# A change to a kernel

A Trainium2 kernel in raw Bass. Each change is traced through the code before it is run; then its result is given, and at the end why.

## The inputs

From the reference program:

~~~python
kernel_name = 'mk_metaformer_d1_conv_nchw256_r2_008c9d'
~~~

The reference program's inputs, by name, type and shape:

~~~text
x: float32 [4, 128, 32, 32]
L0_conv_qkv_cmp_w: float32 [128, 384]
L0_conv_qkv_cmp_b: float32 [384]
L0_conv_qkv_slc_w: float32 [128, 384]
L0_conv_qkv_slc_b: float32 [384]
L0_conv_cmpk_w1: float32 [2048, 256]
L0_conv_cmpk_b1: float32 [256]
L0_conv_cmpk_w2: float32 [256, 128]
L0_conv_cmpk_b2: float32 [128]
L0_conv_cmpv_w1: float32 [2048, 256]
L0_conv_cmpv_b1: float32 [256]
L0_conv_cmpv_w2: float32 [256, 128]
L0_conv_cmpv_b2: float32 [128]
L0_conv_pos_embed: float32 [1, 16, 128]
L0_conv_win_qkv_w: float32 [128, 384]
L0_conv_win_qkv_b: float32 [384]
L0_conv_win_proj_w: float32 [128, 128]
L0_conv_win_proj_b: float32 [128]
L0_conv_win_bias_table: float32 [169, 4]
L0_conv_proj_cmp_w: float32 [128, 128]
L0_conv_proj_cmp_b: float32 [128]
L0_conv_proj_slc_w: float32 [128, 128]
L0_conv_proj_slc_b: float32 [128]
L0_conv_gate_w1: float32 [128, 32]
L0_conv_gate_b1: float32 [32]
L0_conv_gate_w2: float32 [32, 3]
L0_conv_gate_b2: float32 [3]
L0_ffn_Wr: float32 [128, 8]
L0_ffn_br: float32 [8]
L0_ffn_ln_g: float32 [8, 128]
L0_ffn_ln_b: float32 [8, 128]
L0_ffn_W1: float32 [8, 128, 512]
L0_ffn_b1: float32 [8, 512]
L0_ffn_W2: float32 [8, 512, 128]
L0_ffn_b2: float32 [8, 128]
~~~

## The kernel

This version passes the check below. Parts that the changes do not touch are left out, as marked.

~~~python
import concourse.bass as bass
from concourse import mybir
import itertools
from contextlib import ExitStack
F32 = mybir.dt.float32
U32 = mybir.dt.uint32
ALU = mybir.AluOpType
ACT = mybir.ActivationFunctionType
AX = mybir.AxisListType
B, C, H, W = 4, 128, 32, 32
# ... lines 11 to 16 stand in the diff
NPOS = KS * KS
NBH = (H - KS) // 2 + 1
NB = NBH * NBH
M0, M1 = 128, NB - 128
# ... lines 21 to 26 left out
NQ = 4
# ... lines 28 to 40 left out
NRING = 3
PSLOT = 6
O_LAG = 6
# ... lines 44 to 52 left out
NTILE = [2 * len(g) * N // 128 + E - 1 for g in BATCH]
# ... lines 54 to 62 left out
TSTEP = 24
# ... lines 64 to 92 left out
ROW_GB, ROW_BR = ROW_STEP + TSTEP, ROW_STEP + TSTEP + 3
ROW_BASE1 = ROW_BR + E
NROW = ROW_BASE1 + E
def psum_plan():
    plan, uses = {}, [0] * 8
    def put(bank, name):
        plan[name] = (bank, uses[bank])
        uses[bank] += 1
    def around(banks):
        turn = itertools.cycle(banks)
        def fill(*names):
            for name in names:
                put(next(turn), name)
        return fill
    def scores(s, t, b):
        for i in range(HEADS):
            put(i, f"S{s}{t}{i}@{b}")
    def turned(s, t, b):
        for k in range(2):
            put(4 + k, f"T{s}{t}{'ab'[k]}@{b}")
# ... lines 113 to 124 stand in the diff
                scores("c", t + 1, b)
            extra(*compressed_extras(b, t))
            if t >= NT + 1:
                put(0, f"SW{t - NT - 1}@{b}")
        extra = around((4, 5, 6, 7))
        if h < B:
            put(3, f"mk@{h}")
# ... lines 132 to 195 left out
    return ([f"fh{k}"] if 0 <= k - H_LAG < NALL else []) + [f"fx{k}"]
def compressed_extras(b, t):
# ... lines 198 to 207 stand in the diff
        names += [f"{n}@{prev}" for n in before_it.get(t, ())]
        names += [f"{n}@{b}" for n in late_head.get(t, ())]
    return names + [f"{n}@{b}" for n in own.get(t, ())]
# ... lines 211 to 220 left out
def build(nc, x, wqkv_c, wqkv_s, wqkv_w, w1k, w1v, w2k, w2v, gate_w1, gate_w2, projs, wr, fw1, fw2, fb1,
          fgb, fb2, bias_tab, cols_d, rows_d, ident_d, bias_d, before_d, pad_d, xs_d, z_d, t_d, out):
    plan, fills = psum_plan()
    with ExitStack() as ctx:
# ... lines 225 to 231 left out
        w1_sb = sb("w1_sb", [128, E * WPK])
# ... lines 233 to 238 left out
        gw2_sb = sb("gw2_sb", [128, NQ * 3])
# ... lines 240 to 242 left out
        before = sb("before", [128, 128])
# ... lines 244 to 246 left out
        rows = sb("rows", [128, NROW])
# ... lines 248 to 250 left out
        def col(name, p0=0, p1=128):
            return cols[p0:p1, COL[name]:COL[name] + 1]
        x_sb = sb("x_sb", [128, N])
# ... lines 254 to 270 left out
        hk = sb("hk", [128, 2, NB])
        hv = sb("hv", [128, 2, NB])
        r_gh = sb("r_gh", [128, N])
        gh = r_gh
# ... lines 275 to 277 left out
        b1k = sb("b1k", [128, 2])
# ... lines 279 to 287 left out
        PT = R[:, 0:2 * HEADS * PSLOT * 128].rearrange("p (a h n) -> p a h n", a=2, h=HEADS)
# ... lines 289 to 304 left out
        g_cmp, g_win = wx_room[:, 0:N], wx_room[:, N:2 * N]
# ... lines 306 to 339 left out
        mv = sb("mv", [128, NT, 2])
# ... lines 341 to 345 left out
        ge = sb("ge", [128, NT, 3])
# ... lines 347 to 378 left out
        w2_in, win_in, tail_in, ffn_in = sem("w2_in"), sem("win_in"), sem("tail_in"), sem("ffn_in")
# ... lines 380 to 384 left out
        xwin_ready = sem("xwin_ready")
# ... lines 386 to 394 left out
        xt_ready, xn_ready = sem("xt_ready"), sem("xn_ready")
# ... lines 396 to 409 left out
        def bank(name):
            k = plan[name][0]
            return ps[:, 512 * k:512 * k + 512]
        def filled(name):
            k, n = plan[name]
            return bank_full[k], n + 1
        def copied(name):
            k, n = plan[name]
            return bank_read[k], n + 2
        def full_sem(name):
            return bank_full[plan[name][0]]
        def read_sem(name):
            return bank_read[plan[name][0]]
# ... lines 423 to 439 left out
        def _(sp):
            sp.dma_start(x_sb[:, :], x[0, :, :]).then_inc(x_in, 16)
            sp.dma_start(ident[:, :], ident_d).then_inc(const_in, 16)
            sp.dma_start(cols[:, :], cols_d).then_inc(const_in, 16)
            sp.dma_start(rows[:, :], rows_d[0, :].partition_broadcast(128)).then_inc(const_in, 16)
# ... lines 445 to 451 left out
            sp.dma_start(w1k_sb, w1k.rearrange("(c s) n -> c s n", s=NPOS)).then_inc(wk_in, 16)
            sp.dma_start(w1v_sb, w1v.rearrange("(c s) n -> c s n", s=NPOS)).then_inc(wv_in, 16)
# ... lines 454 to 464 left out
            sp.dma_start(x_sb[:, :], x[1, :, :]).then_inc(x_in, 16)
            for b in range(B):
                if b + 2 < B:
                    sp.wait_ge(*filled(f"xt1@{b + 1}"))
                    sp.dma_start(x_sb[:, :], x[b + 2, :, :]).then_inc(x_in, 16)
# ... lines 470 to 472 left out
                for i in range(SEL_SP):
                    idx = sp.value_load(topc[0:1, i:i + 1], min_val=0, max_val=NBLK - 1)
# ... lines 475 to 481 stand in the diff
                                     fw2[:, C * c:C * c + C, :].rearrange("e p n -> p e n")).then_inc(ffn_in, 16)
                    sp.dma_start(fw_sb[:, :, O_B1:O_B1 + HC], fb1).then_inc(ffn_in, 16)
# ... lines 484 to 540 left out
        def _(pool):
# ... lines 542 to 545 left out
            gp.memset(gw2_sb[:, :], 0.0).then_inc(zeroed, 1)
# ... lines 547 to 549 left out
            for q in range(NQ):
                pool.dma_start(gw2_sb[GH * q:GH * q + GH, 3 * q:3 * q + 3], gate_w2).then_inc(win_in, 16)
# ... lines 552 to 554 left out
            def second_inverse_root(k, b):
                inverse_root(k)
                pool.wait_ge(rstd_ready, k + 1)
                gp.tensor_tensor(var2[:, 0, :], rstd[:, :], mv[:, :, 1], ALU.mult).then_inc(rstd2_step, 1)
# ... lines 559 to 561 left out
                gp.tensor_scalar(var2[:, 0, :], var2[:, 1, :], EPS_T, None, ALU.add).then_inc(rstd2_step, 1)
                pool.wait_ge(rstd2_step, 4 * b + 3)
                gp.tensor_tensor(rstd2[:, :], var2[:, 0, :], minus_half[:, :], ALU.pow).then_inc(rstd2_step, 1)
            def windows_of_image(h):
                pool.wait_ge(*copied(f"xh0@{h}"))
                pool.wait_ge(*copied(f"xh1@{h}"))
                if h > 0:
                    pool.wait_ge(*filled(f"vw{NVW - 1}@{h - 1}"))
                    pool.wait_ge(*filled(f"qw{len(WPARTS) - 1}@{h - 1}"))
# ... lines 571 to 665 left out
        def _(act):
            sc = nc.scalar
            def copy_out(name, dst, src=None, bias=None, scale=1.0):
# ... lines 669 to 674 left out
                ins.then_inc(read_sem(name), 1)
            def image_by_tokens(h, i):
                copy_out(f"xt{i}@{h}", x_tok[h % 2][:, 4 * i:4 * i + 4, :].rearrange("p t c -> p (t c)"))
# ... lines 678 to 685 left out
            def router_input(b, i):
                copy_out(f"tt{i}@{b}", xtT[:, 512 * i:512 * i + 512])
            def window_queries(b, i):
                dst, n = wparts(qwT, i)
                copy_out(f"qw{i}@{b}", dst, bank(f"qw{i}@{b}")[:, 0:n], bias=col("bq_w"))
            def window_values(b, g):
# ... lines 692 to 698 left out
                last.then_inc(read_sem(name), 1)
            def window_keys(h, i):
                name = f"kw{i}@{h}"
                act.wait_ge(*filled(name))
                for k, (mask, bias) in enumerate((("even", "bk_we"), ("odd", "bk_wo"))):
                    dst, n = wparts(kbdw[:, k, :], i)
                    last = sc.activation(dst, bank(name)[:, 0:n], ACT.Identity, bias=col(bias), scale=col(mask))
# ... lines 706 to 716 stand in the diff
                    last = sc.activation(hk[:, a, :], hk[:, a, :], ACT.Gelu, bias=b1k[:, a:a + 1])
                last.then_inc(hk_ready, 1)
            def gate_hidden(h):
                name = f"gh@{h}"
# ... lines 721 to 727 stand in the diff
                    if h % 2 == 0:
                        act.wait_ge(max_ready, 2 * (b * 2 * NT + (NT if s == "s" else 0) + t) + h // 2 + 1)
                    name = f"S{s}{t}{h}@{b}"
                    total = Z[:, t % NRING, h:h + 1] if s == "c" else Zs[:, t, h:h + 1]
                    sc.activation(Pb[t % NRING][:, h, 0:m], bank(name)[:, 0:m], ACT.Exp,
                                  bias=nmx[:, t % NRING, h:h + 1], accum_out=total).then_inc(read_sem(name), 1)
            def second_chunk(b, s, t, m1):
                name = f"T{s}{t}b@{b}"
                act.wait_ge(*filled(name))
                dst = PT[0:m1, 1, :, 128 * (t % PSLOT):128 * (t % PSLOT) + 128]
                src = bank(name)[0:m1, :].rearrange("p (h n) -> p h n", h=HEADS)
                if s == "c":
                    sc.activation(dst, src, ACT.Copy, accum_out=impacc[0:m1, 1, t:t + 1]).then_inc(read_sem(name), 1)
                else:
                    sc.activation(dst, src, ACT.Copy).then_inc(read_sem(name), 1)
            def second_pay(b):
                act.wait_ge(xn_ready, b + 1)
                sc.activation(pay[:, 1, :, 0:C], pay[:, 0, :, 0:C], ACT.Copy).then_inc(pay2_ready, 1)
            def second_weight(b):
                act.wait_ge(ldif_ready, b + 1)
                sc.activation(ldif[:, 1, :], ldif[:, 0, :], ACT.Exp).then_inc(lexp_ready, 1)
            def opening():
# ... lines 750 to 757 left out
                    queries(f"qc{i}@0", qT, i, 0)
# ... lines 759 to 768 stand in the diff
            def gates_by_rows(b):
                name = f"gb@{b}"
# ... lines 771 to 773 left out
            def compressed_tiles(b):
                h, prev = b + 1, b - 1
                for t in range(NT + F_LAG):
                    if t < NT:
                        exps(b, "c", t, NB)
                    if 0 <= t - C_LAG < NT:
                        second_chunk(b, "c", t - C_LAG, M1)
# ... lines 781 to 788 stand in the diff
                        for i in range(2):
                            router_input(prev, i)
                    if t == 3:
                        if h < B:
                            for i in range(2):
                                image_by_tokens(h, i)
                        if prev >= 0:
                            second_pay(prev)
# ... lines 797 to 806 stand in the diff
                            for i in range(2):
# ... lines 808 to 822 stand in the diff
                    if t == 10:
                        window_values(b, 2)
                        window_values(b, 3)
                        gates_by_channels(b, "gw", g_win)
            def window_stage(b):
                h = b + 1
                for g in range(NGRP + OW_LAG):
# ... lines 830 to 836 left out
                    if 0 <= g - PW_LAG < NGRP:
                        for p in pairs_of(g - PW_LAG):
# ... lines 839 to 841 left out
                            sc.activation(ptw[0:WTOK, p % 4, :, 0:np_],
                                          bank(name)[0:WTOK, :].rearrange("p (h n) -> p h n", h=HEADS)[:, :, 0:np_],
                                          ACT.Copy).then_inc(read_sem(name), 1)
            def selected_tiles(b):
                h = b + 1
                for t in range(NT + F_LAG):
# ... lines 848 to 853 left out
                    if t == O_LAG:
# ... lines 855 to 861 stand in the diff
                    if t == NT + 1 and h < B:
# ... lines 863 to 881 left out
            def expert_step(k):
# ... lines 883 to 890 left out
                for c in range(HC):
                    last = sc.activation(hT(n)[:, 128 * c:128 * c + 128], bank(f"fh{k}")[:, C * c:C * c + C], ACT.Gelu,
                                         bias=wx(n)[:, O_B1 + c:O_B1 + c + 1])
                last.then_inc(read_sem(f"fh{k}"), 1)
# ... lines 895 to 923 left out
        def _(dve):
# ... lines 925 to 943 left out
            def row_variances(eps):
# ... lines 945 to 948 left out
                ve.tensor_scalar(vpe[:, :], mv[:, :, 1], eps, None, ALU.add).then_inc(var_ready, 1)
# ... lines 950 to 956 left out
            def window_keys(h, i):
                name = f"kw{i}@{h}"
                dve.wait_ge(*filled(name))
                for k, mask in enumerate(("even", "odd")):
# ... lines 961 to 973 stand in the diff
            def gates(h):
                dve.wait_ge(gate_exp_ready, h + 1)
                link(ve.tensor_scalar(ge[:, :, :], ge[:, :, :], 1.0, None, ALU.add))
                ve.reciprocal(gtok[:, :, :], ge[:, :, :]).then_inc(gates_ready, 1)
                dve.wait_ge(gates_ready, h + 1)
# ... lines 979 to 986 left out
            def branch_output(b, s, i):
                name, scale = f"O{s}{i}@{b}", f"{'gc' if s == 'c' else 'zs'}{i}@{b}"
                dst, by = (ocT, g_cmp) if s == "c" else (osT, z_slc)
                dve.wait_ge(*copied(scale))
                dve.wait_ge(*filled(name))
                ve.tensor_tensor(dst[:, 512 * i:512 * i + 512], bank(name), by[:, 512 * i:512 * i + 512], ALU.mult)\
                  .then_inc(read_sem(name), 1)
# ... lines 994 to 1007 left out
            def first_chunk(b, s, t):
                name = f"T{s}{t}a@{b}"
                dve.wait_ge(*filled(name))
                dst = PT[:, 0, :, 128 * (t % PSLOT):128 * (t % PSLOT) + 128]
                src = bank(name).rearrange("p (h n) -> p h n", h=HEADS)
                if s == "c":
                    ve.tensor_scalar(dst, src, 1.0, None, ALU.mult, ALU.add,
                                     accum_out=impacc[:, 0, t:t + 1]).then_inc(read_sem(name), 1)
                else:
                    ve.tensor_copy(dst, src).then_inc(read_sem(name), 1)
            def window_scores(b, g):
# ... lines 1019 to 1022 left out
                ve.scalar_tensor_tensor(
# ... lines 1024 to 1026 left out
                    op0=ALU.mult, op1=ALU.add).then_inc(read_sem(f"SW{g}@{b}"), 1)
# ... lines 1028 to 1038 left out
            def window_outputs(b, q):
# ... lines 1040 to 1049 left out
                last.then_inc(read_sem(name), 1)
            def top_blocks(b):
                name = f"imp@{b}"
                dve.wait_ge(*filled(name))
                ve.tensor_copy(imprun[0:1, 0, :], bank(name)[0:1, 0:NB]).then_inc(read_sem(name), 1)
# ... lines 1055 to 1086 left out
            def selected_values(b):
                flip(b, 1, "bv_s")
                ve.scalar_tensor_tensor(
                    out=vselT[:, :].rearrange("p (k i) -> p k i", i=NPOS), in0=kflip[:, :, 1, :],
                    scalar=col("m1"), in1=khalf[:, :, :], op0=ALU.mult, op1=ALU.add).then_inc(vselT_ready, 1)
            def image_half(b, j):
# ... lines 1093 to 1096 left out
                ve.tensor_tensor(t_tok[:, q, :].rearrange("p t c -> p (t c)"), bank(name),
                                 x_tok[b % 2][:, q, :].rearrange("p t c -> p (t c)"), ALU.add)\
                  .then_inc(read_sem(name), 1)
                dve.wait_ge(*copied(name))
                row_sums(t_tok, range(HT * j, HT * j + HT), t_ready if j and b + 1 < B else None)
            def router_logits(b):
                name = f"rt@{b}"
                dve.wait_ge(*filled(name))
                ve.tensor_tensor(lg[:, :, :], bank(name)[:, 0:NT * E].rearrange("p (t e) -> p t e", e=E),
                                 rows[:, ROW_BR:ROW_BR + E].unsqueeze(1).to_broadcast([128, NT, E]), ALU.add)\
                  .then_inc(read_sem(name), 1)
# ... lines 1108 to 1126 left out
            def router_counts(b):
# ... lines 1128 to 1136 left out
                ve.tensor_scalar(dest[:, :], dest[:, :], float(N), None, ALU.add).then_inc(dest_ready, 1)
            def ranks(b):
# ... lines 1139 to 1148 left out
                last.then_inc(read_sem(name), 1)
# ... lines 1150 to 1156 left out
            def payload(b):
                dve.wait_ge(xt_ready, b * 2 + 2)
# ... lines 1159 to 1164 left out
            def opening():
                for i in range(2):
                    dve.wait_ge(*copied(f"xt{i}@0"))
# ... lines 1168 to 1170 left out
                for i in range(2):
                    name = f"vc{i}@0"
                    dve.wait_ge(*filled(name))
                    ve.tensor_scalar(vcT[:, 16 * i:16 * i + 16, :].rearrange("p r c -> p (r c)"), bank(name),
                                     col("bv_c"), None, ALU.add).then_inc(read_sem(name), 1)
                window_keys(0, 0)
                window_keys(0, 2)
                dve.wait_ge(*filled("pb"))
                ve.tensor_copy(pos_rows, bank("pb")[:, 0:2 * C]).then_inc(read_sem("pb"), 1)
# ... lines 1180 to 1187 stand in the diff
                    if t < NT:
                        maxima(b, "c", t, NB)
                    if 1 <= t <= NT:
                        divide(b, t - 1)
                    if 0 <= t - C_LAG < NT:
# ... lines 1193 to 1205 stand in the diff
                            dve.wait_ge(*copied(f"xt{i}@{h}"))
                        row_sums(x_tok[h % 2])
# ... lines 1208 to 1211 left out
                    if t == 5 and h < B:
                        if prev >= 0:
                            dve.wait_ge(*filled(f"tt1@{prev}"))
# ... lines 1215 to 1220 stand in the diff
                        branch_output(b, "c", 0)
                    if t == 7 and prev >= 0:
# ... lines 1223 to 1229 left out
            def window_stage(b):
# ... lines 1231 to 1233 left out
                ve.tensor_reduce(impcol[0:M1, 1:2], impacc[0:M1, 1, :], AX.X, ALU.add).then_inc(impcol_ready, 1)
# ... lines 1235 to 1279 left out
            def step(ins):
# ... lines 1281 to 1294 left out
            def table_columns(q):
# ... lines 1296 to 1304 left out
                ve.tensor_tensor(tab[0:m, 1:2], tabf[0:m, 1:2], first, ALU.add).then_inc(tab_columns, 1)
            def table_rows(q):
                m, at_ = NTILE[q], NTILE[0] * q
# ... lines 1308 to 1312 left out
            def expert_step(k):
# ... lines 1314 to 1326 left out
                last.then_inc(read_sem(name), 1)
# ... lines 1328 to 1333 left out
            def result(b, halves):
                k = b % 2
                total = zz[k][0]
                for j in halves:
# ... lines 1338 to 1341 left out
                    ve.tensor_tensor(total[:, q], total[:, q], zz[k][1][:, q], ALU.add).then_inc(sum_half, 1)
                    dve.wait_ge(sum_half, 2 * b + j + 1)
                    ve.tensor_tensor(total[:, q], total[:, q], t_all[b][:, q], ALU.add).then_inc(sum_ready, 1)
# ... lines 1345 to 1392 left out
        def _(pe):
            mm, tr = nc.tensor.matmul, nc.tensor.transpose
            claimed = [0] * 8
            def claim(name):
                k, n = plan[name]
                assert n == claimed[k], (name, n, claimed[k])
                claimed[k] += 1
                pe.wait_ge(bank_read[k], n + 1)
            def transposes(name, srcs, k, m):
                claim(name)
                for j, src in enumerate(srcs):
                    last = tr(bank(name)[0:m, k * j:k * j + k], src, ident[0:k, 0:k])
                last.then_inc(full_sem(name), 1)
            def project(name, weights, rhs, n):
                claim(name)
# ... lines 1408 to 1417 stand in the diff
                    transposes(f"xh{i}@{h}", [xhat_tok[:, 4 * i + j, :] for j in range(4)], 128, 128)
            def block_projection(h, name, k):
# ... lines 1420 to 1422 left out
            def slc_queries(h):
                for i in range(2):
                    project(f"qs{i}@{h}", qkvs_sb[:, 0:C], pixels(i), 512)
            def gate_hidden(h):
# ... lines 1427 to 1431 left out
                last.then_inc(full_sem(name), 1)
            def window_projection(b, name, k, i):
                w0, nw = WPARTS[i]
                project(f"{name}{i}@{b}", qkvw_sb[:, C * k:C * k + C], xwin[:, w0:w0 + nw, 0:WTOK], nw * WTOK)
            def window_values(b, g):
# ... lines 1437 to 1442 left out
                last.then_inc(full_sem(name), 1)
            def key_layer(h, steps_):
                for step in steps_:
                    a, s = divmod(step, NPOS)
                    if step == 0:
                        for i in range(2):
                            pe.wait_ge(*copied(f"kc{i}@{h}"))
                        claim(f"mk@{h}")
                    r, c = divmod(s, KS)
                    last = mm(bank(f"mk@{h}")[:, NB * a:NB * a + NB], w1k_sb[:, s, C * a:C * a + C],
                              kcT[:, r:r + 2 * NBH - 1:2, c:c + 2 * NBH - 1:2],
                              start=(s == 0), stop=(s == NPOS - 1))
                    if step == 2 * NPOS - 1:
                        last.then_inc(full_sem(f"mk@{h}"), 1)
# ... lines 1457 to 1472 stand in the diff
                else:
                    pe.wait_ge(*copied(f"mk@{h}"))
                name = f"k2@{h}"
                claim(name)
# ... lines 1477 to 1492 stand in the diff
                        last = mm(bank(name)[0:m, C * i:C * i + C], hv[:, a, M0 * i:M0 * i + m], w2v_sb[:, a, :],
                                  start=(a == 0), stop=(a == 1))
                last.then_inc(full_sem(name), 1)
            def scores(b, s, t, m):
                q = qT if s == "c" else qTs
                for h in range(HEADS):
                    claim(f"S{s}{t}{h}@{b}")
                pe.nop(nofuse=True)
                for h in range(HEADS):
                    name, p0 = f"S{s}{t}{h}@{b}", HD * h
                    mm(bank(name)[:, 0:m], q[p0:p0 + HD, 128 * t:128 * t + 128], kbd[p0:p0 + HD, 0:m],
                       start=True, stop=True).then_inc(full_sem(name), 1)
            def first_scores(h):
                pe.wait_ge(*copied(f"qc1@{h}"))
                pe.wait_ge(*copied(f"k2@{h}"))
# ... lines 1508 to 1516 left out
            def branch_output(b, s, i, chunks):
# ... lines 1518 to 1529 left out
                last.then_inc(full_sem(name), 1)
            def window_scores(b, g):
# ... lines 1532 to 1535 left out
                for i, p in enumerate(pairs_of(g)):
                    for j, w in enumerate(windows_of(p)):
                        for k in range(2):
# ... lines 1539 to 1542 left out
                            if i == len(pairs_of(g)) - 1 and j == len(windows_of(p)) - 1:
                                last.then_inc(wscore_half if k else full_sem(f"SW{g}@{b}"), 1)
            def window_turns(b, q):
                pe.wait_ge(wprob_ready, b * NGRP + q + 1)
                for i, p in enumerate(pairs_of(q)):
# ... lines 1548 to 1555 left out
                    last.then_inc(full_sem(name), 1)
            def window_outputs(b, q):
# ... lines 1558 to 1567 left out
                last.then_inc(full_sem(name), 1)
            def gates_by_channels(b, which, i):
                pe.wait_ge(gates_ready, b + 1)
                for j in range(2):
                    transposes(f"{which}{j}@{b}", [gtok[:, HT * j + t, i:i + 1].to_broadcast([128, 128]) for t in range(HT)], 128, 128)
# ... lines 1573 to 1577 left out
            def two_branches_by_tokens(b, j):
                if j == 0:
                    pe.wait_ge(*copied(f"gb@{b}"))
# ... lines 1581 to 1585 left out
                for t in range(HT):
                    for i, src in ((0, ocT), (2, owT)):
                        mm(bank(f"pj{j}@{b}")[:, C * t:C * t + C], src[:, 128 * (HT * j + t):128 * (HT * j + t) + 128],
                           proj_sb[:, i, :], start=False, stop=False)
            def third_branch_by_tokens(b, j):
                pe.wait_ge(*copied(f"Os{j}@{b}"))
                for t in range(HT):
# ... lines 1593 to 1602 stand in the diff
                name = f"rt@{b}"
                claim(name)
                pe.nop(nofuse=True)
                for t in range(NT):
                    last = mm(bank(name)[:, E * t:E * t + E], xtT[:, 128 * t:128 * t + 128], wr_sb[:, :],
                              start=True, stop=True)
                last.then_inc(full_sem(name), 1)
            def ranks(b):
                pe.wait_ge(picks_ready, b + 1)
                name = f"rk@{b}"
                claim(name)
                mm(bank(name)[:, 0:NT * E], before[:, :], picks[:, :, :], start=True, stop=False)
                last = mm(bank(name)[:, 0:NT * E], ones[:, :], cum[:, 0:NT, :], start=False, stop=True)
                if last_of_batch(b):
# ... lines 1617 to 1623 stand in the diff
                block_projection(0, "vc", 2)
                block_projection(0, "qc", 0)
                pe.wait_ge(win_in, 16 * (1 + NQ))
                gate_hidden(0)
                pe.wait_ge(xwin_ready, 1)
                for i in range(len(WPARTS)):
                    window_projection(0, "kw", 1, i)
                pe.wait_ge(wk_in, 16)
                claim("pb")
                for i in range(NPOS // 4):
                    for j in range(4):
                        s = 4 * i + j
                        last = mm(bank("pb")[32 * j:32 * j + 32, 0:2 * C], cols[:, COL_POS + s:COL_POS + s + 32],
                                  w1k_sb[:, s, :], start=(i == 0), stop=(i == NPOS // 4 - 1))
                last.then_inc(full_sem("pb"), 1)
                key_layer(0, range(2 * NPOS))
                pe.wait_ge(*copied("pb"))
                claim("pc")
                for a in range(2):
                    last = mm(bank("pc")[:, a:a + 1], pos_rows[:, C * a:C * a + C], col("quads"),
# ... lines 1644 to 1653 stand in the diff
                h, prev = b + 1, b - 1
                for t in range(NT + F_LAG):
                    if 0 <= t - T_LAG < NT:
                        turned_probabilities(b, "c", t - T_LAG, (M0, M1))
# ... lines 1658 to 1698 stand in the diff
                        if prev >= 0:
                            ranks(prev)
                    if t == 10:
                        window_values(b, 2)
                        window_values(b, 3)
                        gates_by_channels(b, "gw", 2)
                    if t + 1 < NT:
                        scores(b, "c", t + 1, NB)
                    if t >= NT + 1:
                        if t == NT + 1:
                            for i in range(len(WPARTS)):
                                pe.wait_ge(*copied(f"qw{i}@{b}"))
                                pe.wait_ge(*copied(f"kw{i}@{b}"))
                            pe.nop(nofuse=True)
                        window_scores(b, t - NT - 1)
            def window_stage(b):
# ... lines 1715 to 1721 left out
                mm(bank(name)[0:1, M0:NB], impcol[0:M1, 1:2], ident[0:M1, 0:M1], start=True, stop=True)\
                    .then_inc(full_sem(name), 1)
                branch_output(b, "c", 1, (M0, M1))
                for g in range(W_EARLY, NGRP + OW_LAG):
# ... lines 1726 to 1741 left out
                    if g == SEL_STEP:
# ... lines 1743 to 1750 left out
                        last.then_inc(full_sem(name), 1)
            def selected_tiles(b):
                h = b + 1
                for t in range(NT + F_LAG):
# ... lines 1755 to 1761 stand in the diff
                        pe.wait_ge(vselT_ready, b + 1)
                        transposes(f"vt@{b}", [vselT[:, 128 * a:128 * a + 128] for a in range(2)], 128, 128)
                    if t == O_LAG + 1:
# ... lines 1765 to 1789 left out
            def table_rows(q):
# ... lines 1791 to 1796 left out
                last.then_inc(full_sem(f"tb{q}"), 1)
            def expert_step(k):
                n = k - H_LAG
                if 0 <= n < NALL:
# ... lines 1801 to 1807 left out
                    last.then_inc(full_sem(f"fh{k}"), 1)
# ... lines 1809 to 1826 left out
                last.then_inc(full_sem(name), 1)
# ... lines 1828 to 1831 left out
            def last_seam_and_experts(b):
                two_branches_by_tokens(b, 1)
                branch_output(b, "s", 1, (128, 128))
                expert_step(STEP_OS)
# ... lines 1836 to 1842 stand in the diff
                        ranks(b)
# ... lines 1844 to 1860 left out
def kernel(**inputs):
# ... lines 1862 to 1866 left out
    def put(name, v):
        v = v.reshape(-1)
        cols[:v.size, COL[name]] = v
# ... lines 1870 to 1873 left out
    for s, k in (("c", "cmp"), ("s", "slc"), ("w", "win")):
        bias = p[f"qkv_{k}_b" if s != "w" else "win_qkv_b"]
# ... lines 1876 to 1891 left out
    put("gate_b1", np.tile(p["gate_b1"], NQ))
# ... lines 1893 to 1902 left out
    rows = np.zeros((1, NROW), np.float32)
# ... lines 1904 to 1910 left out
    biases = np.zeros((HT, 3, HT, C), np.float32)
# ... lines 1912 to 1940 left out
~~~

## The check

Each version is built for the chip and then run in the instruction-level simulator with its race detector on. The run must end, and the outputs must be finite and agree with the reference within bounds. A version can fail by a data race, a semaphore race, a deadlock, NaN or inf, wrong values, a read of memory that it has not written, or a refusal by the build. The simulator fills memory that was never written with NaN and refuses most reads of bytes that still belong to an earlier tile. The race detector takes semaphore waits and drains, with what follows from them, as order. Queue order serves between TensorE's matmuls and transposes, except in the row-tile case below; on another engine it does not order a compute instruction's write after an earlier compute instruction's read, whatever the distance. It also counts as data races, when nothing orders them, two engines on one PSUM bank and 32-partition quadrant, reads included; two matmuls from different row tiles of one tiling mode into one bank and quadrant; and two Pool instructions in which different Q7 cores both read or both write the same 16 partitions, the cores being counted from each operand's start partition. A wait on an engine's compute instruction covers its earlier compute instructions. Most reads of SBUF or PSUM bytes last written under another tensor's name are refused, padding included.

## Change 1, to the kernel above

~~~diff
--- before.py
+++ after.py
@@ -11,6 +11,7 @@
 N = H * W
 NT = N // 128
 HT = NT // 2
+MW_SLOTS = 4
 HEADS, HD = 4, 32
 SCALE = HD ** -0.5
 KS = 4
@@ -113,12 +114,16 @@
     late = around((6, 0, 1, 2, 3, 7, 4, 5))
     every = around(range(8))
     every(*(f"{n}@0" for n in ("xt0", "xt1", "xh0", "xh1", "kc0", "kc1", "vc0", "vc1", "qc0", "qc1", "gh",
-                               "kw0", "kw1", "kw2")), "pb", "mk@0", "pc", "mv@0", "k2@0", "gv@0")
+                               "kw0", "kw1", "kw2")), "pb", "mk@0", "pc", "mv@0", "k2@0")
     scores("c", 0, 0)
     for b in range(B):
         h = b + 1
-        extra = around((6, 7))
+        put(6, f"mw@{b}")
         for t in range(NT + F_LAG):
+            if t == 0:
+                extra = around((7,))
+            if t == MW_SLOTS:
+                extra = around((7, 6))
             if 0 <= t - T_LAG < NT:
                 turned("c", t - T_LAG, b)
             if t + 1 < NT:
@@ -198,10 +203,10 @@
     h, prev = b + 1, b - 1
     following = {3: ("xt0", "xt1"), 6: ("xh0", "xh1"), 8: ("kc0", "kc1"), 9: ("vc0", "vc1")}
     before_it = {2: ("tt0", "tt1"), 3: ("rt",), 9: ("rk",)}
-    late_head = {0: ("gv", "kw0"), 1: ("kw1",), 4: ("kw2",)}
-    own = {1: ("vw0",), 4: ("gc0", "gc1"), 5: ("qs0", "qs1", "qw0"), 6: ("qw1",), 7: ("vw1", "qw2"),
-           8: ("gb",), 10: ("vw2", "vw3", "gw0", "gw1")}
-    names = [f"Oc0@{b}"] if t == O_LAG + 1 else []
+    late_head = {0: ("kw0",), 1: ("kw1",), 4: ("kw2",)}
+    own = {1: ("vw0",), 4: ("qs0", "qs1"), 5: ("gv", "qw0"), 6: ("gc0", "gc1"), 7: ("vw1", "qw1"),
+           8: ("gb", "qw2"), 10: ("vw2", "vw3", "gw0", "gw1")}
+    names = [f"Oc0@{b}"] if t == O_LAG + 1 else [f"gg@{b}"] if t == 0 else []
     if h < B:
         names += [f"{n}@{h}" for n in following.get(t, ())]
     if prev >= 0:
@@ -475,7 +480,7 @@
                     sp.dma_start(xg[:, i, :], xblk[:, bass.ds(idx, 1), :].rearrange("p a s -> p (a s)")).then_inc(xg_in, 16)
                 if b + 2 == B:
                     sp.wait_ge(*copied(f"mk@{b + 1}"))
-                    sp.wait_ge(*copied(f"mv@{b + 1}"))
+                    sp.wait_ge(*copied(f"mw@{b + 1}"))
                     sp.dma_start(fw_sb[:, :, 0:HF], fw1.rearrange("e p n -> p e n")).then_inc(ffn_in, 16)
                     for c in range(HC):
                         sp.dma_start(fw_sb[:, :, W1X + C * c:W1X + C * c + C],
@@ -706,11 +711,16 @@
                 last.then_inc(read_sem(name), 1)
             def key_blocks(h):
                 copy_out(f"k2@{h}", kbd[:, 0:NB], bank(f"k2@{h}")[:, 0:NB], bias=col("b2k"))
-            def hidden_from_bank(name, dst, biases):
+            def hidden_keys_from_bank(h):
+                name = f"mk@{h}"
                 act.wait_ge(*filled(name))
                 for a in range(2):
-                    last = sc.activation(dst[:, a, :], bank(name)[:, NB * a:NB * a + NB], ACT.Gelu, bias=biases[a])
+                    last = sc.activation(hk[:, a, :], bank(name)[:, NB * a:NB * a + NB], ACT.Gelu, bias=b1k[:, a:a + 1])
                 last.then_inc(read_sem(name), 1)
+            def hidden_values(h, a):
+                name = f"{('mv', 'mw')[a]}@{h}"
+                act.wait_ge(*filled(name))
+                sc.activation(hv[:, a, :], bank(name)[:, 0:NB], ACT.Gelu, bias=col(f"b1v{a}")).then_inc(read_sem(name), 1)
             def hidden_keys_in_place(h):
                 act.wait_ge(*copied(f"mk@{h}"))
                 for a in range(2):
@@ -721,7 +731,7 @@
                 act.wait_ge(*filled(name))
                 sc.activation(gh[:, 0:QTOK], bank(name)[:, 0:QTOK], ACT.Gelu, bias=col("gate_b1")).then_inc(read_sem(name), 1)
             def gate_exp(h):
-                act.wait_ge(*copied(f"gv@{h}"))
+                act.wait_ge(*copied(f"gg@{h}"))
                 sc.activation(ge[:, :, :], ge[:, :, :], ACT.Exp, scale=-1.0).then_inc(gate_exp_ready, 1)
             def exps(b, s, t, m):
                 for h in range(HEADS):
@@ -759,10 +769,9 @@
                 gate_hidden(0)
                 window_keys(0, 1)
                 act.wait_ge(*copied("pc"))
-                hidden_from_bank("mk@0", hk, [b1k[:, a:a + 1] for a in range(2)])
-                hidden_from_bank("mv@0", hv, [col(f"b1v{a}") for a in range(2)])
+                hidden_keys_from_bank(0)
+                hidden_values(0, 0)
                 key_blocks(0)
-                gate_exp(0)
             def gates_by_channels(b, which, dst):
                 for i in range(2):
                     copy_out(f"{which}{i}@{b}", dst[:, 512 * i:512 * i + 512])
@@ -781,8 +790,8 @@
                     if t == 0 and prev >= 0:
                         window_keys(b, 0)
                     if t == 1:
+                        gate_exp(b)
                         if prev >= 0:
-                            gate_exp(b)
                             window_keys(b, 1)
                         window_values(b, 0)
                     if t == 2 and prev >= 0:
@@ -797,10 +806,10 @@
                     if t == 4:
                         if prev >= 0:
                             window_keys(b, 2)
-                        gates_by_channels(b, "gc", g_cmp)
-                    if t == 5:
+                        hidden_values(b, 1)
                         for i in range(2):
                             queries(f"qs{i}@{b}", qTs, i, 1)
+                    if t == 5:
                         window_queries(b, 0)
                     if t == 6:
                         if h < B:
@@ -808,15 +817,16 @@
                                 pixels(h, i)
                         if prev >= 0:
                             second_weight(prev)
-                        window_queries(b, 1)
+                        gates_by_channels(b, "gc", g_cmp)
                     if t == 7:
                         window_values(b, 1)
-                        window_queries(b, 2)
+                        window_queries(b, 1)
                     if t == 8:
                         if h < B:
                             for i in range(2):
                                 block_keys(h, i)
                         gates_by_rows(b)
+                        window_queries(b, 2)
                     if t == 9 and h < B:
                         for i in range(2):
                             block_values(h, i)
@@ -855,7 +865,7 @@
                         selected_scales(b, 0)
                     if t == NT and h < B:
                         hidden_keys_in_place(h)
-                        hidden_from_bank(f"mv@{h}", hv, [col(f"b1v{a}") for a in range(2)])
+                        hidden_values(h, 0)
                         gate_hidden(h)
                     if t == NT + 1:
                         selected_scales(b, 1)
@@ -961,13 +971,17 @@
                     dst, n = wparts(kbdw[:, k, :], i)
                     last = ve.tensor_scalar(dst, bank(name)[:, 0:n], col("bk_w"), col(mask), ALU.add, ALU.mult)
                 last.then_inc(read_sem(name), 1)
-            def compressed_values_and_gates(h):
+            def gate_logits(h):
+                name = f"gg@{h}"
+                dve.wait_ge(*filled(name))
+                for j in range(NT // NQ):
+                    at_ = 3 * NQ * j
+                    last = ve.tensor_tensor(ge[:, j:NT:NT // NQ, :], bank(name)[:, at_:at_ + 3 * NQ].rearrange("p (q g) -> p q g", g=3),
+                                            rows[:, ROW_GB:ROW_GB + 3].unsqueeze(1).to_broadcast([128, NQ, 3]), ALU.add)
+                last.then_inc(read_sem(name), 1)
+            def compressed_values(h):
                 name = f"gv@{h}"
                 dve.wait_ge(*filled(name))
-                for j in range(NT // NQ):
-                    at_ = 2 * C + 3 * NQ * j
-                    ve.tensor_tensor(ge[:, j:NT:NT // NQ, :], bank(name)[:, at_:at_ + 3 * NQ].rearrange("p (q g) -> p q g", g=3),
-                                     rows[:, ROW_GB:ROW_GB + 3].unsqueeze(1).to_broadcast([128, NQ, 3]), ALU.add)
                 ve.tensor_tensor(v_sb[:, 0, :], bank(name)[:, 0:C], rows[:, ROW_B2V:ROW_B2V + C], ALU.add)
                 ve.tensor_tensor(v_sb[0:M1, 1, :], bank(name)[0:M1, C:2 * C], rows[0:M1, ROW_B2V:ROW_B2V + C],
                                  ALU.add).then_inc(read_sem(name), 1)
@@ -1180,8 +1194,6 @@
                 dve.wait_ge(*filled("pc"))
                 ve.tensor_tensor(b1k[:, :], bank("pc")[:, 0:2], cols[:, COL["b1k0"]:COL["b1k0"] + 2], ALU.add)\
                   .then_inc(read_sem("pc"), 1)
-                compressed_values_and_gates(0)
-                gates(0)
             def compressed_tiles(b):
                 h, prev = b + 1, b - 1
                 for t in range(NT + F_LAG):
@@ -1193,13 +1205,14 @@
                         first_chunk(b, "c", t - C_LAG)
                     if t == 0 and prev >= 0:
                         row_variances(EPS_T)
-                        compressed_values_and_gates(b)
                     if t == 1 and prev >= 0:
                         dve.wait_ge(*filled(f"xh1@{b}"))
                         normalised(2 * prev + 2, t_tok, xt_tok, xt_ready)
                     if t == 2 and prev >= 0:
                         payload(prev)
-                    if t == 3 and prev >= 0:
+                    if t == 0:
+                        gate_logits(b)
+                    if t == 3:
                         gates(b)
                     if t == 3 and h < B:
                         for i in range(2):
@@ -1215,6 +1228,8 @@
                         normalised(2 * b + 1, x_tok[h % 2], xhat_tok, xhat_tok_ready)
                     if t == 5 and prev >= 0:
                         router_maxima(prev)
+                    if t == 5:
+                        compressed_values(b)
                     if t == 6 and prev >= 0:
                         router_choices(prev)
                     if t == O_LAG + 1:
@@ -1408,10 +1423,9 @@
                 mm(bank(name)[:, 0:n], weights, rhs, start=True, stop=True).then_inc(full_sem(name), 1)
             def pixels(i):
                 return xhatT[:, 16 * i:16 * i + 16, :]
-            def image_by_tokens(h):
+            def image_by_tokens(h, i):
                 pe.wait_ge(x_in, h * 16 + 16)
-                for i in range(2):
-                    transposes(f"xt{i}@{h}", [x_sb[:, 512 * i + 128 * j:512 * i + 128 * j + 128] for j in range(4)], 128, 128)
+                transposes(f"xt{i}@{h}", [x_sb[:, 512 * i + 128 * j:512 * i + 128 * j + 128] for j in range(4)], 128, 128)
             def normalised_image(h):
                 for i in range(2):
                     pe.wait_ge(xhat_tok_ready, h * 2 + i + 1)
@@ -1457,16 +1471,21 @@
             def value_layer(h, steps_):
                 for step in steps_:
                     a, s = divmod(step, NPOS)
+                    name = f"{('mv', 'mw')[a]}@{h}"
                     if step == 0:
                         for i in range(2):
                             pe.wait_ge(*copied(f"vc{i}@{h}"))
-                        claim(f"mv@{h}")
+                    if s == 0:
+                        claim(name)
                     r, c = divmod(s, KS)
-                    last = mm(bank(f"mv@{h}")[:, NB * a:NB * a + NB],
+                    last = mm(bank(name)[:, 0:NB],
                               w1v_sb[:, s, C * a:C * a + C], vcT[:, r:r + 2 * NBH - 1:2, c:c + 2 * NBH - 1:2],
                               start=(s == 0), stop=(s == NPOS - 1))
-                    if step == 2 * NPOS - 1:
-                        last.then_inc(full_sem(f"mv@{h}"), 1)
+                    if s == NPOS - 1:
+                        last.then_inc(full_sem(name), 1)
+            def value_part(h, t, j):
+                at_ = NPOS + NPOS // MW_SLOTS * t + NPOS // MW_SLOTS // 2 * j
+                value_layer(h, range(at_, at_ + NPOS // MW_SLOTS // 2))
             def compressed_keys(h):
                 if h > 0:
                     pe.wait_ge(hk_ready, h)
@@ -1477,16 +1496,21 @@
                 for a in range(2):
                     last = mm(bank(name)[:, 0:NB], w2k_sb[:, a, :], hk[:, a, :], start=(a == 0), stop=(a == 1))
                 last.then_inc(full_sem(name), 1)
-            def compressed_values_and_gates(h):
-                name = f"gv@{h}"
+            def gate_logits(h):
+                name = f"gg@{h}"
                 pe.wait_ge(*copied(f"gh@{h}"))
                 claim(name)
                 pe.nop(nofuse=True)
                 for j in range(NT // NQ):
-                    at_ = 2 * C + 3 * NQ * j
-                    mm(bank(name)[:, at_:at_ + 3 * NQ], gh[:, 128 * j:128 * j + 128], gw2_sb[:, :],
-                       start=True, stop=True)
+                    at_ = 3 * NQ * j
+                    last = mm(bank(name)[:, at_:at_ + 3 * NQ], gh[:, 128 * j:128 * j + 128], gw2_sb[:, :],
+                              start=True, stop=True)
+                last.then_inc(full_sem(name), 1)
+            def compressed_values(h):
+                name = f"gv@{h}"
                 pe.wait_ge(*copied(f"mv@{h}"))
+                pe.wait_ge(*copied(f"mw@{h}"))
+                claim(name)
                 pe.nop(nofuse=True)
                 for i, m in enumerate((M0, M1)):
                     for a in range(2):
@@ -1593,10 +1617,9 @@
                     last = mm(bank(f"pj{j}@{b}")[:, C * t:C * t + C], osT[:, 128 * (HT * j + t):128 * (HT * j + t) + 128],
                               proj_sb[:, 1, :], start=False, stop=(t == HT - 1))
                 last.then_inc(full_sem(f"pj{j}@{b}"), 1)
-            def router_input(b):
-                for i in range(2):
-                    pe.wait_ge(xt_ready, b * 2 + i + 1)
-                    transposes(f"tt{i}@{b}", [xt_tok[:, 4 * i + j, :] for j in range(4)], 128, 128)
+            def router_input(b, i):
+                pe.wait_ge(xt_ready, b * 2 + i + 1)
+                transposes(f"tt{i}@{b}", [xt_tok[:, 4 * i + j, :] for j in range(4)], 128, 128)
             def router_logits(b):
                 for i in range(2):
                     pe.wait_ge(*copied(f"tt{i}@{b}"))
@@ -1617,7 +1640,8 @@
                     last = mm(bank(name)[:, NT * E:NT * E + E], ones[:, :], cum[:, NT, :], start=True, stop=True)
                 last.then_inc(full_sem(name), 1)
             def opening():
-                image_by_tokens(0)
+                for i in range(2):
+                    image_by_tokens(0, i)
                 normalised_image(0)
                 pe.wait_ge(proj_in, 32)
                 block_projection(0, "kc", 1)
@@ -1644,10 +1668,9 @@
                               start=True, stop=True)
                 last.then_inc(full_sem("pc"), 1)
                 pe.wait_ge(wv_in, 16)
-                value_layer(0, range(2 * NPOS))
+                value_layer(0, range(NPOS))
                 pe.wait_ge(w2_in, 32)
                 compressed_keys(0)
-                compressed_values_and_gates(0)
                 pe.wait_ge(tail_in, 80)
                 first_scores(0)
             def compressed_tiles(b):
@@ -1658,41 +1681,52 @@
                     if t == O_LAG + 1:
                         pe.wait_ge(*copied(f"gv@{b}"))
                         branch_output(b, "c", 0, (M0, M1))
-                    if t == 0 and prev >= 0:
-                        compressed_values_and_gates(b)
-                        pe.wait_ge(xwin_ready, b + 1)
-                        window_projection(b, "kw", 1, 0)
+                    if t == 0:
+                        gate_logits(b)
+                        value_part(b, t, 0)
+                        if prev >= 0:
+                            pe.wait_ge(xwin_ready, b + 1)
+                            window_projection(b, "kw", 1, 0)
+                        value_part(b, t, 1)
                     if t == 1:
                         if prev >= 0:
                             window_projection(b, "kw", 1, 1)
+                        value_part(b, t, 0)
+                        value_part(b, t, 1)
                         window_values(b, 0)
-                    if t == 2 and prev >= 0:
-                        router_input(prev)
+                    if t == 2:
+                        for i in range(2):
+                            if prev >= 0:
+                                router_input(prev, i)
+                            value_part(b, t, i)
                     if t == 3:
-                        if h < B:
-                            image_by_tokens(h)
+                        for i in range(2):
+                            if h < B:
+                                image_by_tokens(h, i)
+                            value_part(b, t, i)
                         if prev >= 0:
                             router_logits(prev)
                     if t == 4:
                         if prev >= 0:
                             window_projection(b, "kw", 1, 2)
-                        gates_by_channels(b, "gc", 0)
+                        slc_queries(b)
                     if t == 5:
-                        slc_queries(b)
+                        compressed_values(b)
                         window_projection(b, "qw", 0, 0)
                     if t == 6:
                         if h < B:
                             for i in range(2):
                                 pe.wait_ge(*copied(f"qs{i}@{b}"))
                             normalised_image(h)
-                        window_projection(b, "qw", 0, 1)
+                        gates_by_channels(b, "gc", 0)
                     if t == 7:
                         window_values(b, 1)
-                        window_projection(b, "qw", 0, 2)
+                        window_projection(b, "qw", 0, 1)
                     if t == 8:
                         if h < B:
                             block_projection(h, "kc", 1)
                         gates_by_rows(b)
+                        window_projection(b, "qw", 0, 2)
                     if t == 9:
                         if h < B:
                             block_projection(h, "vc", 2)
@@ -1755,7 +1789,7 @@
                     if 0 <= t - T_LAG < NT:
                         turned_probabilities(b, "s", t - T_LAG, (128, 128))
                     if t < NT and h < B:
-                        value_layer(h, range(4 * t, 4 * t + 4))
+                        value_layer(h, range(2 * t, 2 * t + 2))
                     if t + 1 < NT:
                         scores(b, "s", t + 1, 256)
                     if t == T_LAG - 1:
@@ -1836,7 +1870,8 @@
                 third_branch_by_tokens(b, 1)
                 for k in range(STEP_OS + 1, NSTEP):
                     if k == STEP_TT:
-                        router_input(b)
+                        for i in range(2):
+                            router_input(b, i)
                     if k == STEP_RT:
                         router_logits(b)
                     if k == STEP_RK:
~~~

### Trace

1. Hunks in diff order.
 - MW_SLOTS = 4.
 - The plan drops `gv@0` from the opening, puts `mw@b` in bank 6, and sends extras to bank 7 for t<4 and to (7, 6) from t=4.
 - `compressed_extras` adds `gg@b` at t=0 and moves `qs` to t=4, `gv` to 5, `gc` to 6, `qw1` to 7 and `qw2` to 8.
 - SP waits for `mw` instead of `mv` before the `fw_sb` loads.
 - ACT splits the hidden values into `mv` and `mw` (hv[:,0], hv[:,1]), and gate_exp waits for `gg`. gate_exp, qs, gc and qw are re-slotted.
 - DVE splits the gate logits (t=0) from the compressed values (t=5). gates runs at t=3 for every image, and the opening loses both.
 - PE makes the same splits. value_layer half 1 runs in t=0..3, and half 0 in selected_tiles at two steps per t.

2. Step coverage. NPOS=16. Opening: `range(NPOS)` is a=0, s=0..15. Selected tiles: 2t..2t+1 for t=0..7 covers 0..15. `value_part`: 16+4t+2j, two steps each; t=0 gives 16-17 and 18-19, t=2 gives 24..27, t=3 j=1 gives 30-31. Each group starts at s=0 and stops at s=15. Complete.

3. Does anything enter bank 6 while the `mw` group is open? A `start` there would clear its has_written bits, by the Trainium skill's PSUM page. Scores use banks 0..3, turned uses 4 and 5, and extras for t<4 use 7 only. The `mw` claim occurs at t=0 and the next bank 6 name is at t=4. The group stays alone.

4. Claim order against plan, b≥1.
 - t0: gg, kw0 on 7. PE: gate_logits, part, kw0, part.
 - t1: kw1, vw0. t2: tt0, tt1. t3: xt0, xt1, rt, all on 7.
 - t4: kw2 7, qs0 6, qs1 7.
 - t5: gv 6, qw0 7.
 - t6: xh0 6, xh1 7, gc0 6, gc1 7.
 - t7: Oc0 6, vw1 7, qw1 6.
 - t8: kc0 7, kc1 6, gb 7, qw2 6.
 - t9: vc0 7, vc1 6, rk 7.
 PE issues these in the same order. For b=0 without kw2: qs0 7, qs1 6, gv 7, qw0 6. The claim assertion holds. In the opening `mv@0` lands in bank 1 and `k2@0` in 2, then the scores take 0..3; `mw@0` follows `pb` in bank 6 and `gg@0` follows `mk@0` in bank 7.

5. Can sharing one bank deadlock PE against ACT or DVE?
 - t0: kw0 needs gg read. DVE does maxima(0), whose scores were issued earlier, row_variances, then gate_logits.
 - t1: kw1 needs kw0 read by ACT at its t0. vw0 needs kw1 read by ACT t1, whose gate_exp needs gg read at DVE t0.
 - t2: tt1 needs tt0 copied by ACT t2. ACT first does exps(2), with scores issued at the end of PE t1, and a second chunk whose turn PE issued at the top of this step or before, provided the unseen lags are ordered so.
 - t3: xt1 and rt wait on ACT t3 copies, whose scores come from the end of PE t2.
 - t4: kw2 needs rt read by DVE. The DVE call is in left-out lines. Under the old plan gc0 followed rt in bank 6 at the same PE step t4, so that wait is not placed earlier.
 No cycle appears in the printed lines.

6. t4 and t5. qs0 in bank 6 claims after `mw` is read. ACT t4 runs window_keys, `hidden_values(b, 1)`, then the queries: matching order. At t5 PE gv waits copied mv and mw, then claims bank 6 after qs0. DVE t5 compressed_values waits filled gv, and its maxima(5) uses scores issued at the end of PE t4. PE gets Oc0 at t7 after `copied(gv)`. All reachable.

7. t6 and t7. ACT drains xh, then second_weight, then gc. ldif_ready presumably comes from DVE router_maxima at t5, which waits for nothing at t7. gc0 reaches `branch_output` on DVE at t7 through `copied(scale)`. qw1 in bank 6 waits Oc0 read at DVE t7, whose maxima(7) scores left PE at t6. qw2 is drained at ACT t8 and PE waits for it at t9. Fine.

8. hv. Is hv[:,0] overwritten by image h before gv@b has read it? ACT waits filled `mv@h`, on matmuls issued after gv@b at PE t5, and a wait covers earlier ones. hv[:,1] at t4 waits filled `mw@b`, later than gv@(b-1). Both reads of hv follow `copied` waits. The nop carries them ahead of the matmuls, as before.

9. vcT and w1v_sb live longer. vcT of image b is now read until t3 of its compressed tiles; the next write, block_values(h), is at t9 behind filled vc@h, later on PE. w1v_sb lies under fw_sb, presumably: SP now waits copied `mw@3`, drained at t4 of image 3. Does SP owe image 3 something before that? x_in for image 3 was issued at b=1, and h=4 does not exist. Lines 484-540 are out. Other aliases of vcT are not printed either.

10. Gates. ge: DVE writes at t0, inc on the last of two ops. ACT waits copied gg, DVE gates waits gate_exp_ready b+1. gate_logits(b+1) follows that wait and the gates_ready wait. gtok is written at t3 as before for b≥1 and is first read by gc at t6 behind gates_ready. gh is read at t0 after `copied(gh)`. For b=0 gw2_sb is covered by the win_in wait in the opening.

11. xhatT, qTs, v_sb. qs at t4 reads xhatT of b, which is overwritten at t6 after xh, behind the qs waits. qTs of b-1 was last read by scores before this PE point. v_sb is now written later, after older readers and before Oc0 by `copied(gv)`. g_cmp is also written later. w2v_sb was awaited by `w2_in, 32`.

12. Operand rules. gate_logits reads one PSUM input per DVE instruction, columns 0..23. hidden_values reads [128, 225] at bank start. Row tiling: scores have one bank per head, and value_part uses full K in its own bank, so row tiles do not share a bank. router_input and image_by_tokens are called with the new argument at every printed call.

13. Weighing. No printed line gives a race, cycle or missing data. The riskiest access is the longer-lived vcT/w1v_sb read in t=0..3, closed by `sp.wait_ge(*copied(f"mw@{b + 1}"))` and by the PE order before vc. Next is the serial use of bank 7, closed by ACT and DVE draining in plan order. What remains is unseen aliases. The forecast is that it passes.

Verdict before the run: it passes the check (chance of passing: 84 in 100).

### Result

The version passed the check. It also gave the right result on a Trainium2 chip.

## Why change 1 passed

A near version failed with a data race:

~~~text
RaceCondition: Single-core race (core 0)
READ(w1_sb) without proper synchronization with prior op WRITE(w1_sb) that updates ffn_in to 16, but this READ only waited on ffn_in >= 0. The prior op is SDMA packets on HWDGE queue of SP (qSPDynamicHW) engines 0,1,2,3,4,5,6,7,8,9,10,11,12,13,14,15 (#50 on engine 0).
Prior Instruction I-479 :  SP DMACopy wait:S[bank_read6]>=58 out=[dt.float32@w1_sb_set:[[8240, 128], [1030, 8], [1, 512]]] in=[dt.float32@fw1_set:[[512, 128], [65536, 8], [1, 512]]] queue=qSPDynamicHW mode=Copy oob_is_err=True cce_op=AluOpType.bypass single_packet=False ant_dge_precooked=True  update:S[ffn_in]+=16
[cut]
~~~

From that version to this one:

~~~diff
--- before.py
+++ after.py
@@ -481,5 +481,5 @@
                 if b + 2 == B:
                     sp.wait_ge(*copied(f"mk@{b + 1}"))
-                    sp.wait_ge(*copied(f"mv@{b + 1}"))
+                    sp.wait_ge(*copied(f"mw@{b + 1}"))
                     sp.dma_start(fw_sb[:, :, 0:HF], fw1.rearrange("e p n -> p e n")).then_inc(ffn_in, 16)
                     for c in range(HC):
~~~

After the change, half 1 of the value layer for image 3 runs in `compressed_tiles(3)`, t = 0 to 3, instead of in the selected tiles of image 2. `w1v_sb` must therefore keep its weights longer, while SP reloads the room for the experts' weights in its b = 2 pass.

`sp.wait_ge(*copied(f"mw@{b + 1}"))` keeps this right. `copied` of `mw@3` is met only by `hidden_values(3, 1)`, and that activation waited on `filled`, which `value_layer` raises on the s = 15 matmul. The check's rule that a wait on an engine's compute instruction covers its earlier compute instructions then orders every half-1 read before the load.

The near version waited on `mv@3`, which now means half 0 only. Its message names I-479, an SP DMACopy of `fw1` into `w1_sb` behind `bank_read6` at 58, against a READ of `w1_sb` that waited on `ffn_in` only at 0. The reader is cut off; it is likely a half-1 matmul reading `w1v_sb`. The write being named `w1_sb` shows that `fw_sb` lies in that buffer. The one differing line removes the race. The near version on a chip: not run.

Bank 6 stays with the `mw` group until t = 4, since `extra = around((7,))` sends the early extras to bank 7. This keeps another name's `claim` in bank 6, which waits for `mw` to be read, from standing on PE ahead of the group's remaining matmuls, where it would deadlock.

The trace in hindsight. The forecast was right. Step 9 decided it: it found that the `w1v_sb` reads last longer and named the SP wait on `mw@3`, the same line the near version lacks; step 13 ranked it as the riskiest. Step 9 rested on a guess, "w1v_sb lies under fw_sb, presumably", which the near message supports by naming `w1_sb` as the buffer of both the write and the read. Steps 5 and 7 rested on left-out lines: the lags, where DVE reads `rt`, and where `ldif_ready` rises. The passing run settles the open doubts about a deadlock there and about aliases of `vcT` for the check, and the chip run separately gave the right result.

To carry over. When part of a layer that reads weights moves to a later stage under a new bank name, check that the load reusing the weights' room waits on the completion of the moved part, not on the old name.
